# A change to a kernel

A Trainium2 kernel in raw Bass. Each change is traced through the code before it is run; then its result is given, and at the end why.

## The inputs

From the reference program:

~~~python
kernel_name = 'mk_perceiver_d1_seqx_r4_73dd31'
~~~

The reference program's inputs, by name, type and shape:

~~~text
x: float32 [1, 128, 512]
ctx_2048: float32 [1, 12544, 512]
mask_BxS2_ff1: float32 [1, 12544]
L0_xattn_Wq: float32 [512, 512]
L0_xattn_bq: float32 [512]
L0_xattn_Wk: float32 [512, 512]
L0_xattn_bk: float32 [512]
L0_xattn_Wv: float32 [512, 512]
L0_xattn_bv: float32 [512]
L0_xattn_Wqf: float32 [64, 32]
L0_xattn_Wkf: float32 [64, 32]
L0_xattn_Wo: float32 [512, 512]
L0_xattn_bo: float32 [512]
L0_attn_w_qkv: float32 [1536, 512]
L0_attn_w_swiglu: float32 [4096, 512]
L0_attn_w_out: float32 [512, 2048]
L0_ffn_w_router: float32 [2, 512]
L0_ffn_w_fc: float32 [2, 2048, 512]
L0_ffn_w_proj: float32 [2, 512, 2048]
~~~

## The kernel

This version passes the check below. Parts that the changes do not touch are left out, as marked.

~~~python
import concourse.bass as bass
from concourse import mybir
from contextlib import ExitStack
P = 128
D = 512
KC = D // P
NH = 16
HD = D // NH
FD = 64
NF = NH * FD
S_CTX = 12544
HALF = 256
# ... lines 13 to 17 left out
NT = S_CTX // P
GRP = P // HD
GF = GRP * FD
NPAIR = NF // P
# ... lines 22 to 28 left out
GK, GQ, GV = 0, 1, 2
GG, GU, GD = (3, 5, 7, 10), (4, 6, 8, 11), (9, 12, 13, 14)
GF_, GP = (15, 16, 17, 19, 21, 23, 25, 27), (18, 20, 22, 24, 26, 28, 29, 30)
NG = 31
NG_EARLY = 7
RAWS, HIS = 11, 8
EARLY = NG_EARLY * KC * D
# ... lines 36 to 45 stand in the diff
    ALU, ACT, AX = mybir.AluOpType, mybir.ActivationFunctionType, mybir.AxisListType
    ctx = ExitStack()
    with ctx:
        def sb(name, shape, dt=f32, where=ctx):
            return where.enter_context(nc.sbuf_tensor(name, shape, dt))
        def sem(name):
            return ctx.enter_context(nc.semaphore(name))
        scope = ExitStack()
        early = sb("early", [P, EARLY], f32, scope)
        scope.close()
        w_lo = [sb(f"w_lo{i}", [P, KC, D], f32r) for i in range(NG_EARLY)]
        x_sb = sb("x_sb", [P, D])
# ... lines 58 to 69 stand in the diff
        rms_eps = sb("rms_eps", [P, 1])
        ones = sb("ones", [P, PAIR])
        den = sb("den", [P, NH])
        rden = sb("rden", [P, NH])
        logit = sb("logit", [P, 8])
        w_router = sb("w_router", [P, KC, 2])
        phase = ExitStack()
# ... lines 77 to 84 left out
        keys_2 = sb("keys_2", [P, 2, NPAIR, CHUNK], f32r, phase)
        fb = sb("fb", [P, 2, 2, P], f32, phase)
        kf = sb("kf", [P, 2, NPAIR, P], f32, phase)
        kf_2 = sb("kf_2", [P, 2, NPAIR, 2, P], f32r, phase)
        v_2 = sb("v_2", [P, 2, NPAIR, 2, PAIR], f32r, phase)
        phase.close()
        kv_parts = sb("kv_parts", [P, NPAIR, 2, P])
        kv_k = sb("kv_k", [P, NPAIR, PAIR])
        ksum_k = sb("ksum_k", [P, NPAIR, PAIR])
# ... lines 94 to 102 left out
        x1 = sb("x1", [P, D])
        eq = sb("eq", [P, D])
        w_hi = [sb("w_hi0", [P, KC, D], f32r)]
        gate = sb("gate", [P, 2, D])
        hid = sb("hid", [P, 2, D])
        w_hi.append(sb("w_hi1", [P, KC, D], f32r))
        w_o = sb("w_o", [P, KC, D])
        w_hi.append(sb("w_hi2", [P, KC, D], f32r))
        raw_x = []
        def raw_slot(i):
            scope = ExitStack()
            raw_x.append(sb(f"raw{i}", [P, KC, D], f32, scope))
            scope.close()
# ... lines 116 to 118 left out
        w_hi += [sb("w_hi3", [P, KC, D], f32r), sb("w_hi4", [P, KC, D], f32r)]
        raw_slot(9)
        w_hi += [sb(f"w_hi{i}", [P, KC, D], f32r) for i in (5, 6, 7)]
        raw_slot(10)
        z1 = hid[:, 0, :]
        act_T = hid[:, 1, :].rearrange("p (k t) -> p k t", k=KC)
        def raw(g):
            r = g % RAWS
            if r < NG_EARLY:
                return early[:, r * KC * D:(r + 1) * KC * D].rearrange("p (k n) -> p k n", k=KC)
# ... lines 129 to 134 stand in the diff
        def staged(at, n):
            return early[:, STAGE + at:STAGE + at + n]
        wq = staged(0, KC * D).rearrange("p (k n) -> p k n", k=KC)
        wk_raw = staged(KC * D, KC * D).rearrange("p (m k n) -> p m k n", m=KC, k=KC)
        ctx_raw_b = early[:, 0:KC * HALF].rearrange("p (k t) -> p k t", k=KC)
# ... lines 140 to 149 left out
        f_ps = [bank("f_ps0"), bank("f_ps1")]
        kv_ps = ctx.enter_context(nc.psum_tensor("kv_ps", [P, NPAIR, 2, P], f32))
        kv_bank = [kv_ps[:, 2 * b:2 * b + 2, :, :].rearrange("p a b c -> p (a b c)") for b in range(4)]
        k_first = [k_bank, v_bank, kv_bank[2], kv_bank[3]]
        k_ps, v_ps = [k_bank[:, :], v_bank[:, :]], [kv_bank[1], kv_bank[2]]
# ... lines 155 to 161 stand in the diff
        ctxa_loaded = [sem("ctxa_loaded0"), sem("ctxa_loaded1")]
        bdk_loaded = sem("bdk_loaded")
        bias_loaded = sem("bias_loaded")
        wq_loaded = sem("wq_loaded")
        wv_loaded = sem("wv_loaded")
# ... lines 167 to 208 left out
        kf_lo_ready = sem("kf_lo_ready")
# ... lines 210 to 225 left out
        squares_ready = sem("squares_ready")
        gateq_ready = sem("gateq_ready")
        expk_ready = sem("expk_ready")
        wval_ready = sem("wval_ready")
        cum_done = sem("cum_done")
# ... lines 231 to 237 stand in the diff
        w_hi_ready = sem("w_hi_ready")
        w_lo_pool = sem("w_lo_pool")
        w_lo_dve = sem("w_lo_dve")
        group_used = sem("group_used")
        half_done = sem("half_done")
# ... lines 243 to 249 left out
        wk_parts = [slice(0, 1), slice(1, 2), slice(2, 4)]
        ctx0_parts = [(ctx_raw, slice(0, 2), 0), (ctx_raw, slice(2, 4), 0), (ctx_raw_b, slice(0, 2), HALF),
                      (ctx_raw_b, slice(2, 4), HALF)]
        def wait_loaded(eng, g):
            r = g % RAWS
            if g < NG_EARLY:
                eng.wait_ge(early_loaded, 16 * NPIECE)
# ... lines 257 to 265 stand in the diff
        def _(sp):
            def load_wk(i):
                sp.dma_start(wk_raw[:, wk_parts[i], :, :], wk_in[:, wk_parts[i], :, :]).then_inc(wk_loaded[i], 16)
            load_wk(0)
            for b in range(2):
                ks = ctx0_parts[b][1]
                sp.dma_start(ctx_raw[:, ks, :], ctx_in[0, :, ks, :]).then_inc(ctxa_loaded[b], 16)
# ... lines 273 to 300 left out
            def load_group(g):
                sp.dma_start(raw(g).rearrange("p (h k) n -> p h (k n)", h=2),
                             stream_in[2 * g:2 * g + 2, :, :].rearrange("h p f -> p h f")).then_inc(slot_loaded[g % RAWS], 16)
            sp.wait_ge(v_done, NT)
            sp.dma_start(w_o[:, :, :], wo_in).then_inc(wo_loaded, 16)
            sp.wait_ge(f_done, JOBS * NT)
            load_group(7)
            load_group(8)
            sp.wait_ge(kv_done, NT + 1)
# ... lines 310 to 312 left out
            for g in range(RAWS, NG):
                sp.wait_ge(group_used, g - RAWS + 1)
                load_group(g)
            for b in range(2):
                cols = slice(b * D // 2, (b + 1) * D // 2)
                sp.wait_ge(out_ready, b + 1)
                sp.dma_start(out[0, :, cols], hid[:, 0, cols]).then_inc(out_stored, 16)
            sp.wait_ge(out_stored, 32)
        @block.gpsimd
        def _(pool):
            pool.memset(half[:, :], -0.5).then_inc(consts_set, 1)
            pool.memset(ones[:, :], 1.0).then_inc(consts_set, 1)
            pool.memset(ksum_acc[:, :], 0.0).then_inc(consts_set, 1)
# ... lines 326 to 329 left out
            def split_ctx_low(g, s, t, raw=ctx_raw):
                pool.wait_ge(ctx_hi_ready, g - TILES + 1)
                cols = slice(t * P, (t + 1) * P)
                pool.tensor_tensor(ctx_lo[:, s, :, cols], raw[:, :, t % 2 * P:(t % 2 + 1) * P],
                                   ctx_hi[:, s, :, cols].bitcast(f32), ALU.subtract).then_inc(ctx_lo_ready, 1)
            def add_features(n, t, first=False):
                pool.wait_ge(kf_ready, n + 1)
                pool.wait_ge(consts_set, 3) if first else pool.wait_ge(ksum_added, n)
                pool.tensor_tensor(ksum_acc[:, :].rearrange("p (j f) -> p j f", f=P),
                                   ksum_acc[:, :].rearrange("p (j f) -> p j f", f=P), kf[:, t % 2, :, :], ALU.add)\
# ... lines 340 to 349 left out
            pool.tensor_tensor(wv_lo[:, KC // 2:KC, :], wv_raw[:, KC // 2:KC, :],
                               wv_hi[:, KC // 2:KC, :].bitcast(f32), ALU.subtract).then_inc(wv_lo_ready, 1)
            for t in range(TILES):
                split_ctx_low(TILES + t, 1, t, (ctx_raw, ctx_raw_b)[t // 2])
            for t in range(TILES):
                split_ctx_low(2 * TILES + t, 0, t)
                add_features(t, t, first=t == 0)
# ... lines 357 to 360 left out
            period(LAST - 2, 0, splits=LAST_TILES)
            period(LAST - 1, 1, splits=0)
            pool.wait_ge(k_done, KC * (LAST + 1))
            pool.memset(kv_k[:, :, :], 0.0).then_inc(kv_zero, 1)
            pool.memset(ksum_k[:, :, :], 0.0).then_inc(kv_zero, 1)
# ... lines 366 to 391 stand in the diff
            act.activation(stat[:, 31:32], half[:, :], ACT.Copy)
            act.dma_start(bias_cols[:, 0:KC], bq_in).then_inc(bias_loaded, 16)
            act.dma_start(bias_cols[:, KC:2 * KC], bk_in).then_inc(bias_loaded, 16)
            act.dma_start(bdk, bdk_in).then_inc(bdk_loaded, 16)
# ... lines 396 to 400 left out
            def split_tile_high(s, t, raw=ctx_raw):
                act.activation(ctx_hi[:, s, :, t * P:(t + 1) * P], raw[:, :, t % 2 * P:(t % 2 + 1) * P], ACT.Copy)\
                   .then_inc(ctx_hi_ready, 1)
            def keys_high(c, s, m, src, n):
                act.wait_ge(k_done, KC * c + m + 1)
                for h in range(2):
                    rows = slice(PAIR * h, PAIR * (h + 1))
                    act.activation(keys_2[rows, s, 2 * m + h, 0:n], src[rows, 0:n], ACT.Identity,
                                   bias=bias_cols[rows, KC + m:KC + m + 1]).then_inc(k_hi_ready, 1)
            def values_high(n, t, first, bank=v_bank):
                act.wait_ge(v_done, n + 1)
                if not first:
                    act.wait_ge(kv_done, n - 1)
                act.activation(v_2[:, t % 2, :, 0, :], bank[:, :].rearrange("p (j e) -> p j e", e=PAIR),
                               ACT.Copy).then_inc(v_hi_ready, 1)
            def features_share(n, i, first):
                job = JOBS * n + i
                act.wait_ge(f_done, job + 1)
                if not (first and i < 2):
                    act.wait_ge(fsum_ready, job - 1)
                act.activation(fb[:, i % 2, :, :], f_ps[i % 2][:, :].rearrange("p (j x f) -> p j x f", j=2, x=2)
                               [:, :, 1, :], ACT.Copy).then_inc(fb_ready, 1)
            def features_high(n, t):
                act.wait_ge(kf_ready, n + 1)
                act.activation(kf_2[:, t % 2, :, 0, :], kf[:, t % 2, :, :], ACT.Copy).then_inc(kf_hi_ready, 1)
            def features_high_last(b):
                act.wait_ge(kf_ready, NT + b)
                js = slice(b * NPAIR // 2, (b + 1) * NPAIR // 2)
                act.activation(kf_2[:, 1, js, 0, :], kf[:, 1, js, :], ACT.Copy).then_inc(kf_hi_ready, 1)
            def tile(n, t, first=False, keys=(), splits=()):
                features_share(n, 0, first and t == 0)
                if not (first and t == 0):
                    features_high(n - 1, t - 1)
                features_share(n, 1, first and t == 0)
                values_high(n, t, first)
# ... lines 436 to 453 left out
            def split_wk_high(i):
                act.wait_ge(wk_loaded[i], 16)
                act.activation(wk_hi[:, wk_parts[i], :, :], wk_raw[:, wk_parts[i], :, :], ACT.Copy).then_inc(wk_hi_ready, 1)
            def split_ctx0_high(i):
                raw, ks, at = ctx0_parts[i]
                act.activation(ctx_hi[:, 0, ks, at:at + HALF], raw[:, ks, :], ACT.Copy).then_inc(ctx0_hi_ready, 1)
# ... lines 460 to 469 left out
            act.activation(bd[:, 0, :], bdk, ACT.Copy).then_inc(bd_hi_ready, 1)
            act.wait_ge(bias_loaded, 32)
            for m in range(KC):
                keys_high(0, 0, m, k_first[m], CHUNK)
                if m == 0:
                    act.wait_ge(wv_loaded, 16)
                    act.activation(wv_hi[:, :, :], wv_raw, ACT.Copy).then_inc(wv_hi_ready, 1)
# ... lines 477 to 483 left out
            for t in range(TILES):
                tile(t, t, first=t < 2, keys=((1, 1, t, k_bank, CHUNK),), splits=((4 + t // 2, 0, t),))
            with act.Fori(1, LAST - 3, 2) as c:
                period(c, 1)
                period(c + 1, 0)
            period(LAST - 3, 1)
            period(LAST - 2, 0, splits=LAST_TILES)
# ... lines 491 to 503 stand in the diff
            weight_half(0, 0)
            tile_last(NT - 1, 1)
            weight_half(0, 1)
            for b in range(2):
# ... lines 508 to 511 left out
            for h in range(2):
                rows, cols = slice(FD * h, FD * (h + 1)), slice(HD * h, HD * (h + 1))
                last = act.activation(ksum_k[rows, :, cols],
                                      v_bank[rows, :].rearrange("p (j e) -> p j e", e=PAIR)[:, :, cols], ACT.Copy)
            last.then_inc(ksum_ready, 1)
            act.wait_ge(kv_done, NT)
            for b in range(2):
                act.activation(kv_parts[:, 2 * b:2 * b + 2, :, :], kv_ps[:, 2 * b:2 * b + 2, :, :], ACT.Copy)\
                   .then_inc(kv_left[0], 1)
            act.wait_ge(den_done, 1)
            act.activation(den[:, :], den_ps[:, :].rearrange("p (h e) -> p h e", h=NH)[:, :, 0], ACT.Copy)\
               .then_inc(den_left, 1)
            weight_half(1, 1)
            act.wait_ge(v_done, NT)
            act.wait_ge(f_done, JOBS * NT)
            for g in (2, 3, 4):
                weight_high(g)
            act.wait_ge(kv_done, NT + 1)
            for g in (5, 6):
                weight_high(g)
            def turned_high(n):
                for b in range(2):
# ... lines 534 to 547 stand in the diff
            act.wait_ge(rms_ready, 1)
            act.activation(wexp, k_ps[1], ACT.Exp, scale=stat[:, 10:11]).then_inc(expk_ready, 1)
            act.wait_ge(group_used, GQ + 1)
# ... lines 551 to 562 stand in the diff
                act.wait_ge(group_used, GG[n] + 1)
# ... lines 564 to 589 stand in the diff
                if n >= 2:
                    act.wait_ge(hid_ready, nd + n - 1)
                act.activation(gate[:, n % 2, :], k_ps[n % 2], ACT.Copy, scale=0.5)\
                   .then_inc(fc_half_ready, 1)
            act.wait_ge(logit_neg_ready, 1)
# ... lines 595 to 605 stand in the diff
                pe.matmul(out_ps, st_lo, mv_hi, start=start, stop=False, **kw)
                pe.matmul(out_ps, st_hi, mv_lo, start=False, stop=False, **kw)
                return pe.matmul(out_ps, st_hi, mv_hi, start=False, stop=stop, **kw)
            def keys_0(m, b, first=False):
                cols = slice(b * HALF, (b + 1) * HALF)
                for k in range(KC):
                    if first and k % 2 == 0:
                        pe.wait_ge(ctx0_lo_ready, 2 * b + k // 2 + 1)
                    last = three(k_first[m][:, cols], wk_hi[:, m, k, :], wk_lo[:, m, k, :], ctx_hi[:, 0, k, cols],
                                 ctx_lo[:, 0, k, cols], k == 0, k == KC - 1)
# ... lines 616 to 638 left out
            def values_last(n, s, t, jobs):
# ... lines 640 to 642 left out
                for k in range(KC):
                    value_step(n, s, t, k, k_bank if t else v_bank)
                    feature_job(*jobs[k])
                    if t == 1 and k in (1, 2):
                        if k == 1:
                            pe.wait_ge(v_lo_ready, NT - 1)
                            pe.wait_ge(ksum_added, NT - LAST_TILES)
                        feature_sums(0, k - 1)
            def values_0(jobs):
# ... lines 652 to 658 left out
                for j in range(NPAIR):
                    last = pe.matmul(kv_bank[j // 4][:, (j % 4) * P:(j % 4 + 1) * P], bdq[:, (j % 2) * P:(j % 2 + 1) * P],
# ... lines 661 to 665 left out
            def feature_job(c, s, n, t, i, first=False):
                if t == 0:
                    pe.wait_ge(k_lo_ready, 2 * (KC * c + i + 1))
                if not (first and t == 0 and i < 2):
                    pe.wait_ge(fsum_ready, JOBS * n + i - 1)
                for j in (2 * i, 2 * i + 1):
                    last = pe.matmul(f_ps[i % 2][:, (j % 2) * 2 * P:(j % 2 + 1) * 2 * P],
# ... lines 673 to 675 left out
            def key_values(n, t, first=False):
                pe.wait_ge(v_lo_ready, n + 1)
                pe.wait_ge(kf_lo_ready, n + 1)
                for j in range(NPAIR):
                    last = key_value(j, t, first and j % 2 == 0, False)
# ... lines 681 to 686 left out
            def feature_sums(part, b):
                for j in range(b * NPAIR // 2, (b + 1) * NPAIR // 2):
                    last = pe.matmul(v_bank[:, j * PAIR:(j + 1) * PAIR],
                                     kf[:, part - 1, j, :] if part else ksum_acc[:, j * P:(j + 1) * P], ones[:, :],
                                     start=part == 0 and j == 0, stop=part == LAST_TILES, skip_group_check=True)
                return last
            def period_0():
                for t in range(TILES):
# ... lines 695 to 703 left out
                    if t > 0:
                        key_values(t - 1, t + 1, first=t == 1)
# ... lines 706 to 712 left out
            def period_last(c, s):
# ... lines 714 to 719 left out
                for b in range(2):
                    pe.wait_ge(kf_ready, NT + b)
                    last = feature_sums(2, b)
                last.then_inc(ksumT_done, 1)
                pe.wait_ge(v_lo_ready, NT)
                for b in range(2):
                    pe.wait_ge(kf_lo_ready, NT + b)
                    for j in range(b * NPAIR // 2, (b + 1) * NPAIR // 2):
# ... lines 728 to 733 left out
            def transposes(ps, src):
                for k in range(KC):
                    last = pe.transpose(ps[:, k * P:(k + 1) * P], src[:, k * P:(k + 1) * P], ident[:, :])
# ... lines 737 to 742 left out
                                     stop=k == KC - 1)
                last.then_inc(o_done, 1)
            def wait_low(g, h):
                if (g, h) in DVE_PIECES:
                    pe.wait_ge(w_lo_dve, DVE_PIECES.index((g, h)) + 1)
# ... lines 748 to 758 stand in the diff
                        wait_low(g, k // 2)
                    pe.matmul(ps, x[:, k, :], low(g)[:, k, cols], start=False, stop=False)
            def lo_hi(g, ps, x, cols, stop, turned=0):
# ... lines 762 to 768 stand in the diff
                hi_hi(g, ps, act_hi, full, True, turned)
                hi_lo(g, ps, act_hi, full)
                lo_hi(g, ps, act_lo, full, True, turned).then_inc(group_used, 1)
            pe.wait_ge(consts_set, 3)
            keep_warm(3, ksum_acc[:, 0:P], ksum_acc[:, 0:D])
# ... lines 774 to 777 left out
            for m in range(KC):
                keys_0(m, 1, m == 0)
                if m == 0:
                    pe.wait_ge(ident_loaded, 16)
                    pe.wait_ge(z0_ready, 2)
                    transposes(f_ps[0], z0).then_inc(z0T_done, 1)
            pe.wait_ge(z0T_ready, 1)
            pe.wait_ge(wq_loaded, 32)
            for m in range(KC):
                for k in range(KC):
                    last = pe.matmul(f_ps[1][:, m * P:(m + 1) * P], wq[:, k, m * P:(m + 1) * P],
# ... lines 789 to 800 left out
            for j in range(NPAIR):
                last = pe.matmul(den_ps[:, j * PAIR:(j + 1) * PAIR], qf_T[:, j, :], ksum_k[:, j, :], start=True, stop=True)
            last.then_inc(den_done, 1)
            for part in range(2):
                for b in range(2):
                    pe.wait_ge(kv_left[b], part + 1)
                    for j in (4 * b + 2 * part, 4 * b + 2 * part + 1):
                        for x in range(2):
                            last = pe.matmul(f_ps[b][:, (j % 4) * P:(j % 4 + 1) * P], kv_parts[:, j, x, :], ident[:, :],
# ... lines 810 to 812 left out
            for j in range(NPAIR):
                if j % 4 == 0:
                    pe.wait_ge(kv_k_ready[j // 4], 1)
                last = pe.matmul(num_ps[:, j * PAIR:(j + 1) * PAIR], qf_T[:, j, :], kv_k[:, j, :],
                                 start=True, stop=True)
            last.then_inc(num_done, 1)
            def turn(n, src, ps):
                for b in range(2):
                    pe.wait_ge(act_ready, 2 * n - 1 + b)
                    for k in (0, 1):
                        last = pe.transpose(ps[b][:, k * P:(k + 1) * P], src[:, (2 * b + k) * P:(2 * b + k + 1) * P],
# ... lines 824 to 832 left out
            group(GK, k_ps[1], 2)
            group(GQ, k_ps[0])
            pe.wait_ge(tail_small_loaded, 16 * 4)
            pe.wait_ge(expk_ready, 1)
            pe.matmul(f_ps[0][:, :], tri[:, :], wexp, start=True, stop=True).then_inc(cum_done, 1)
            group(GV, v_ps[0])
            pe.wait_ge(wval_ready, 1)
            pe.matmul(f_ps[1][:, :], tri[:, :], wval, start=True, stop=True).then_inc(cum_done, 1)
            turn(3, att, turn_ps)
            def hidden_turn(n):
                pe.wait_ge(hid_ready, n + 1)
# ... lines 844 to 859 stand in the diff
            for n in range(nd + 2):
                if n < nd:
                    if n >= 2:
                        pe.wait_ge(hid_ready, n - 1)
                    group(GG[n], k_ps[n % 2], 0 if n else 3)
                    group(GU[n], v_ps[n % 2])
# ... lines 866 to 872 stand in the diff
                if n == 0:
                    hi_hi(GF_[0], k_ps[0], act_hi, full, True, 4)
                    hi_lo(GF_[0], k_ps[0], act_hi, full)
                    pe.wait_ge(actT_ready, 8)
                    pe.wait_ge(wr_ready, 1)
# ... lines 878 to 882 left out
                    lo_hi(GF_[0], k_ps[0], act_lo, full, True).then_inc(group_used, 1)
                elif n < 2 * nd:
                    if n >= 2:
                        pe.wait_ge(hid_ready, nd + n - 1)
                    group(GF_[n], k_ps[n % 2])
# ... lines 888 to 894 stand in the diff
            def link(ins):
                links[0] += 1
                ins.then_inc(chain, 1)
                dve.wait_ge(chain, links[0])
            halves = [slice(0, D // 2), slice(D // 2, D)]
            def moments_of(src):
                link(dve.bn_stats(stat[:, 0:6], src))
                link(dve.bn_aggr(stat[:, 6:8], stat[:, 0:6]))
                dve.tensor_scalar(stat[:, 8:9], stat[:, 7:8], LN_EPS, None, ALU.add).then_inc(var_ready, 1)
            def normed(n, dst, src, ready):
                dve.wait_ge(rstd_ready, n)
                for cols in halves:
                    dve.tensor_scalar(dst[:, cols], src[:, cols], stat[:, 6:7], stat[:, 8:9],
                                      ALU.subtract, ALU.mult).then_inc(ready, 1)
            def keys_low(c, s, m, src, n):
                for h in range(2):
                    dve.wait_ge(k_hi_ready, 2 * (KC * c + m) + h + 1)
                    rows, other = slice(PAIR * h, PAIR * (h + 1)), slice(PAIR * (1 - h), PAIR * (2 - h))
                    dve.scalar_tensor_tensor(
                        out=keys_2[other, s, 2 * m + h, 0:n], in0=src[rows, 0:n],
                        scalar=bias_cols[rows, KC + m:KC + m + 1],
                        in1=keys_2[rows, s, 2 * m + h, 0:n].bitcast(f32), op0=ALU.add, op1=ALU.subtract)\
                       .then_inc(k_lo_ready, 1)
            def values_low(n, t, bank=v_bank):
                dve.wait_ge(v_hi_ready, n + 1)
                dve.tensor_tensor(v_2[:, t % 2, :, 1, :], bank[:, :].rearrange("p (j e) -> p j e", e=PAIR),
                                  v_2[:, t % 2, :, 0, :].bitcast(f32), ALU.subtract).then_inc(v_lo_ready, 1)
            def features_sum(n, t, i, first):
                if i == 0 and not first:
                    dve.wait_ge(ksum_added, n - 1)
                    dve.wait_ge(kf_lo_ready, n - 1)
                dve.wait_ge(fb_ready, JOBS * n + i + 1)
                dve.tensor_tensor(kf[:, t % 2, 2 * i:2 * i + 2, :],
                                  f_ps[i % 2][:, :].rearrange("p (j x f) -> p j x f", j=2, x=2)[:, :, 0, :],
                                  fb[:, i % 2, :, :], ALU.add).then_inc(fsum_ready, 1)
# ... lines 930 to 934 left out
            def features_low(n, t):
                dve.wait_ge(kf_hi_ready, n + 1)
                dve.tensor_tensor(kf_2[:, t % 2, :, 1, :], kf[:, t % 2, :, :], kf_2[:, t % 2, :, 0, :].bitcast(f32),
                                  ALU.subtract)\
                   .then_inc(kf_lo_ready, 1)
            def features_low_last(b):
                js = slice(b * NPAIR // 2, (b + 1) * NPAIR // 2)
                dve.wait_ge(kf_hi_ready, NT + b)
                dve.tensor_tensor(kf_2[:, 1, js, 1, :], kf[:, 1, js, :], kf_2[:, 1, js, 0, :].bitcast(f32),
                                  ALU.subtract).then_inc(kf_lo_ready, 1)
            def masked_features_last(b):
                js = slice(b * NPAIR // 2, (b + 1) * NPAIR // 2)
                dve.tensor_scalar(kf[:, 1, js, :], kf[:, 1, js, :], 0.0, mask[:, NT - 1:NT], ALU.max, ALU.mult)\
                   .then_inc(kf_ready, 1)
            def tile(n, t, first=False, keys=()):
                features_sum(n, t, 0, first)
                if not (first and t == 0):
                    features_low(n - 1, t - 1)
                features_sum(n, t, 1, False)
                if first and t == 0:
# ... lines 955 to 974 left out
            def queries_out():
                for b in range(2):
                    dve.wait_ge(qf_done, b + 1)
                    dve.tensor_scalar(qf_T[:, 4 * b:4 * b + 4, :], kv_bank[b].rearrange("p (k t) -> p k t", k=4),
                                      0.0, None, ALU.max).then_inc(qf_ready, 1)
            def wk_low(i):
                dve.wait_ge(wk_hi_ready, i + 1)
                dve.tensor_tensor(wk_lo[:, wk_parts[i], :, :], wk_raw[:, wk_parts[i], :, :],
                                  wk_hi[:, wk_parts[i], :, :].bitcast(f32), ALU.subtract).then_inc(wk_lo_ready, 1)
            def ctx0_low(i):
                raw, ks, at = ctx0_parts[i]
                dve.wait_ge(ctx0_hi_ready, i + 1)
                dve.tensor_tensor(ctx_lo[:, 0, ks, at:at + HALF], raw[:, ks, :],
                                  ctx_hi[:, 0, ks, at:at + HALF].bitcast(f32), ALU.subtract).then_inc(ctx0_lo_ready, 1)
# ... lines 989 to 999 left out
            dve.tensor_tensor(bd[:, 1, :], bdk, bd[:, 0, :].bitcast(f32), ALU.subtract)\
# ... lines 1001 to 1004 left out
            dve.tensor_copy(z0_T, f_ps[0][:, :].rearrange("p (k t) -> p k t", k=KC)).then_inc(z0T_ready, 1)
            dve.wait_ge(wv_hi_ready, 1)
            dve.tensor_tensor(wv_lo[:, 0:KC // 2, :], wv_raw[:, 0:KC // 2, :],
                              wv_hi[:, 0:KC // 2, :].bitcast(f32), ALU.subtract).then_inc(wv_lo_ready, 1)
# ... lines 1009 to 1011 left out
            for m in range(KC):
                last = dve.tensor_scalar(q_T[:, m, :], f_ps[1][:, m * P:(m + 1) * P], bias_cols[:, m:m + 1],
                                         None, ALU.add)
# ... lines 1015 to 1017 left out
            for t in range(TILES):
                tile(t, t, first=t < 2, keys=((1, 1, t, k_bank, CHUNK),))
# ... lines 1020 to 1024 left out
            period(LAST - 1, 1, keys=HALF)
            for t in range(LAST_TILES):
                tile_last(NT - LAST_TILES + t, t)
            dve.wait_ge(fsum_ready, JOBS * NT)
            for b in range(2):
                masked_features_last(b)
            for b in range(2):
                features_low_last(b)
            dve.wait_ge(kv_done, NT + 1)
            for b in (2, 3):
                dve.tensor_copy(kv_parts[:, 2 * b:2 * b + 2, :, :], kv_ps[:, 2 * b:2 * b + 2, :, :])\
                   .then_inc(kv_left[1], 1)
            dve.wait_ge(kv_zero, 2)
            for b in range(2):
                dve.wait_ge(kvT_done, b + 1)
                parts = f_ps[b][:, :].rearrange("p (j x e) -> p j e x", j=4, x=2)
                for h in range(2):
                    rows, cols = slice(FD * h, FD * (h + 1)), slice(HD * h, HD * (h + 1))
                    last = dve.tensor_reduce(kv_k[rows, 4 * b:4 * b + 4, cols], parts[rows, :, cols, :], AX.X, ALU.add)
                last.then_inc(kv_k_ready[b], 1)
            dve.wait_ge(den_left, 1)
            link(dve.tensor_scalar(rden[:, :], den[:, :], DEN_EPS, None, ALU.add))
            link(dve.reciprocal(rden[:, :], rden[:, :]))
# ... lines 1048 to 1050 left out
                return a.unsqueeze(2).to_broadcast([P, NH, HD])
            dve.wait_ge(bv_den_ready, 1)
            dve.wait_ge(num_done, 1)
            link(dve.tensor_tensor(att[:, :], num_ps, att[:, :], ALU.add))
            for b in range(2):
                a = by_head(att[:, :])[:, b * NH // 2:(b + 1) * NH // 2, :]
                dve.tensor_tensor(a, a, per_head(rden[:, :])[:, b * NH // 2:(b + 1) * NH // 2, :], ALU.mult)\
                   .then_inc(act_ready, 1)
            def low_pieces(a, b):
                for g, h in DVE_PIECES[a:b]:
                    low_half(dve, g, h).then_inc(w_lo_dve, 1)
            def turned(n):
                for b in range(2):
                    ks, src = slice(2 * b, 2 * b + 2), turn_ps[b][:, 0:2 * P].rearrange("p (k t) -> p k t", k=2)
                    if n == 1:
                        dve.wait_ge(actT_done, b + 1)
                        dve.tensor_copy(act_T[:, ks, :], src).then_inc(actT_ready, 1)
                    else:
# ... lines 1069 to 1074 stand in the diff
                for b, cols in enumerate(halves):
                    wait(b)
                    link(dve.tensor_tensor(x1[:, cols], x1[:, cols], ps[b], ALU.add))
                    link(dve.bn_stats(moments[:, b, :], x1[:, cols]))
                link(dve.bn_aggr(stat[:, 6:8], moments[:, :, :].rearrange("p b s -> p (b s)")))
                for cols in halves:
                    dve.tensor_scalar(att[:, cols], x1[:, cols], stat[:, 6:7], None, ALU.subtract).then_inc(act_ready, 1)
            centered(o_ps, lambda b: dve.wait_ge(o_done, b + 1))
            dve.tensor_scalar(stat[:, 8:9], stat[:, 7:8], LN_EPS, None, ALU.add)
            link(dve.tensor_scalar(stat[:, 9:10], stat[:, 7:8], 1.0 + RMS_EPS, RMS_EPS * LN_EPS, ALU.mult, ALU.add))
            dve.tensor_scalar(rms_eps[:, :], stat[:, 9:10], RMS_EPS, None, ALU.mult).then_inc(var_ready, 1)
            turned(2)
            dve.wait_ge(rstd_ready, 2)
            link(dve.tensor_scalar(z1, x1[:, :], stat[:, 6:7], stat[:, 8:9], ALU.subtract, ALU.mult))
            link(dve.tensor_tensor(x1[:, :], x1[:, :], z1, ALU.add))
# ... lines 1090 to 1096 stand in the diff
            dve.wait_ge(group_used, GV + 1)
            dve.scalar_tensor_tensor(out=wval, in0=v_ps[0], scalar=stat[:, 9:10], in1=wexp, op0=ALU.mult, op1=ALU.mult)\
               .then_inc(wval_ready, 1)
            dve.wait_ge(gateq_ready, 1)
            link(dve.tensor_tensor(rcum, rcum, eq[:, :], ALU.mult))
            dve.wait_ge(cum_done, 2)
            for cols in halves:
# ... lines 1104 to 1121 stand in the diff
                    if b == 0:
                        dve.wait_ge(half_done, 1 if g == GD[-1] else 2)
# ... lines 1124 to 1132 stand in the diff
            dve.wait_ge(logit_done, 1)
            dve.wait_ge(rstd_ready, 3)
            dve.tensor_tensor(stat[:, 13:14], stat[:, 8:9], stat[:, 8:9], ALU.mult)
            link(dve.tensor_scalar(logit[:, 0:2], v_ps[0][:, 0:2], stat[:, 8:9], None, ALU.mult))
            link(dve.tensor_reduce(logit[:, 2:3], logit[:, 0:2], AX.X, ALU.max))
            dve.tensor_scalar(logit[:, 2:3], logit[:, 2:3], -1.0, None, ALU.mult).then_inc(logit_neg_ready, 1)
            dve.wait_ge(expl_ready, 1)
            link(dve.tensor_reduce(logit[:, 5:6], logit[:, 3:5], AX.X, ALU.add))
            link(dve.reciprocal(logit[:, 5:6], logit[:, 5:6]))
            link(dve.tensor_scalar(logit[:, 3:5], logit[:, 3:5], logit[:, 5:6], stat[:, 13:14], ALU.mult, ALU.mult))
            link(dve.tensor_tensor(logit[:, 6:7], logit[:, 3:4], logit[:, 4:5], ALU.is_ge))
            link(dve.tensor_scalar(logit[:, 7:8], logit[:, 6:7], -1.0, 1.0, ALU.mult, ALU.add))
            link(dve.tensor_tensor(logit[:, 6:8], logit[:, 6:8], logit[:, 3:5], ALU.mult))
            for n in range(2 * nd):
                e = n // nd
                dve.wait_ge(fc_half_ready, n + 1)
                h = gate[:, n % 2, :]
# ... lines 1150 to 1159 stand in the diff
def kernel(**inputs):
    import numpy as np
    import concourse.bacc as bacc
    from concourse.bass_utils import run_bass_kernel_spmd
    a = {k: np.asarray(v) for k, v in inputs.items()}
# ... lines 1165 to 1177 left out
    stream = [None] * NG
    for gs, ws in (((GQ, GK, GV), [by_in(w) for w in (wq, wk, wv)]),
                   (GG, [by_in(w) for w in np.split(w_g, len(GG))]), (GU, [by_in(w) for w in np.split(w_u, len(GU))]),
                   (GD, [w_out[:, n * KC:(n + 1) * KC] for n in range(len(GD))]), (GF_, fc), (GP, proj)):
        for g, w in zip(gs, ws):
            stream[g] = w.reshape(P, 2, PIECE).transpose(1, 0, 2)
    arrays = {
        "x": a["x"][0],
        "ctx": a["ctx_2048"][0].reshape(NH_CTX, HALF, KC, P).transpose(0, 3, 2, 1),
        "mask": a["mask_BxS2_ff1"][0].reshape(NT, P).T,
# ... lines 1188 to 1210 left out
~~~

## The check

Each version is built for the chip and then run in the instruction-level simulator with its race detector on. The run must end, and the outputs must be finite and agree with the reference within bounds. A version can fail by a data race, a semaphore race, a deadlock, NaN or inf, wrong values, a read of memory that it has not written, or a refusal by the build. The simulator fills memory that was never written with NaN and refuses most reads of bytes that still belong to an earlier tile.

## Change 1, to the kernel above

~~~diff
--- before.py
+++ after.py
@@ -36,10 +36,9 @@
 PIECE = 1024
 NPIECE = EARLY // PIECE
 STAGE = EARLY - 8 * PIECE
-POOL_PIECES = [(g, h) for g in range(NG_EARLY) for h in range(2)] + [(g, 1) for g in range(NG_EARLY, NG)]
-EXPERT_HIGH = [(23,), (24,), (25, 26), (27,), (28, 29), (30,), (), ()]
-POOL_LN3 = POOL_PIECES.index((17, 1))
-DVE_PIECES = [(g, 0) for g in range(NG_EARLY, NG)]
+SPLIT = [GK, GQ, GV, GG[0], GU[0], GG[1], GU[1], GG[2], GU[2], GG[3], GU[3], *GF_]
+POOL_PIECES = [(GG[0], 0), (GG[0], 1)]
+DVE_PIECES = [(g, h) for g in SPLIT for h in range(2) if (g, h) not in POOL_PIECES]
 def perceiver_kernel(nc, x_in, ctx_in, mask_in, wq_in, bq_in, wk_in, bk_in, wv_in, bv_in, bdq_in, bdk_in,
                      bo_in, wo_in, wr_in, stream_in, ident_in, tri_in, out):
     f32, f32r = mybir.dt.float32, mybir.dt.float32r
@@ -58,12 +57,9 @@
         ident = sb("ident", [P, P])
         mask = sb("mask", [P, NT])
         bias_cols = sb("bias_cols", [P, 2 * KC])
-        scope = ExitStack()
-        qf_T = sb("qf_T", [P, NPAIR, P], f32, scope)
-        ksum_acc = sb("ksum_acc", [P, NF], f32, scope)
-        scope.close()
-        hid_hi = [sb(f"hid_hi{i}", [P, KC, P], f32r) for i in range(2)]
-        hid_lo = [sb(f"hid_lo{i}", [P, KC, P], f32r) for i in range(2)]
+        qf_T = sb("qf_T", [P, NPAIR, P])
+        ksum_acc = sb("ksum_acc", [P, NF])
+        hid_T2 = [ksum_acc[:, i * D:(i + 1) * D].rearrange("p (k t) -> p k t", k=KC) for i in range(2)]
         stat = sb("stat", [P, 32])
         moments = sb("moments", [P, 2, 6])
         half = sb("half", [P, 1])
@@ -129,6 +125,8 @@
             return raw_x[r - NG_EARLY][:, :, :]
         def low(g):
             return w_lo[g % RAWS]
+        def high(g):
+            return w_hi[SPLIT.index(g) % HIS]
         wexp = kv_parts[:, 0:2, :, :].rearrange("p j x f -> p (j x f)")
         wval = kv_parts[:, 2:4, :, :].rearrange("p j x f -> p (j x f)")
         rcum = kv_parts[:, 4:6, :, :].rearrange("p j x f -> p (j x f)")
@@ -155,7 +153,7 @@
         turn_ps = [kv_bank[3], f_ps[1]]
         o_ps = [v_bank[:, 0:D // 2], kv_bank[1][:, 0:D // 2]]
         num_ps, den_ps = kv_bank[0], v_bank
-        down_ps, half_ps = kv_bank[0], [kv_bank[3][:, 0:D // 2], f_ps[1][:, 0:D // 2]]
+        half_ps = [kv_bank[0][:, 0:D // 2], kv_bank[3][:, 0:D // 2]]
         x_loaded = sem("x_loaded")
         ident_loaded = sem("ident_loaded")
         wk_loaded = [sem(f"wk_loaded{i}") for i in range(3)]
@@ -231,7 +229,6 @@
         gateg_ready = sem("gateg_ready")
         hid_ready = sem("hid_ready")
         hidT_done = sem("hidT_done")
-        hidT_hi_ready = sem("hidT_hi_ready")
         hidT_ready = sem("hidT_ready")
         act_hi_ready = sem("act_hi_ready")
         slot_loaded = [sem(f"slot_loaded{i}") for i in range(RAWS)]
@@ -257,9 +254,9 @@
             else:
                 eng.wait_ge(slot_loaded[r], 16 * (g // RAWS + (r >= NG_EARLY)))
         def low_half(eng, g, h):
-            eng.wait_ge(w_hi_ready, 2 * g + h + 1)
+            eng.wait_ge(w_hi_ready, 2 * SPLIT.index(g) + h + 1)
             ks = slice(2 * h, 2 * h + 2)
-            return eng.tensor_tensor(low(g)[:, ks, :], raw(g)[:, ks, :], w_hi[g % HIS][:, ks, :].bitcast(f32),
+            return eng.tensor_tensor(low(g)[:, ks, :], raw(g)[:, ks, :], high(g)[:, ks, :].bitcast(f32),
                                      ALU.subtract)
         block = ctx.enter_context(nc.Block())
         @block.sync
@@ -366,26 +363,21 @@
             def low_pieces(a, b):
                 for g, h in POOL_PIECES[a:b]:
                     low_half(pool, g, h).then_inc(w_lo_pool, 1)
-            pool.wait_ge(kf_lo_ready, NT + 1)
-            low_pieces(0, 2)
             pool.wait_ge(tail_small_loaded, 16 * 4)
             pool.wait_ge(den_left, 1)
             pool.tensor_tensor(att[:, :].rearrange("p (h e) -> p h e", h=NH),
                                bv[:, :].rearrange("p (h e) -> p h e", h=NH),
                                den[:, :].unsqueeze(2).to_broadcast([P, NH, HD]), ALU.mult).then_inc(bv_den_ready, 1)
-            low_pieces(2, 6)
             rstd(2, 8, 2)
             for i in range(2):
-                low_pieces(6 + i, 7 + i)
                 pool.wait_ge(squares_ready, i + 1)
                 pool.tensor_tensor(stat[:, 10 + i:11 + i], stat[:, 10 + i:11 + i], rms_eps[:, :], ALU.add)\
                     .then_inc(square_eps, 1)
                 pool.wait_ge(square_eps, i + 1)
                 pool.tensor_tensor(stat[:, 10 + i:11 + i], stat[:, 10 + i:11 + i], half[:, 0:1], ALU.pow)\
                     .then_inc(rms_ready, 1)
-            low_pieces(8, POOL_LN3)
+                low_pieces(i, i + 1)
             rstd(3, 8, 1)
-            low_pieces(POOL_LN3, len(POOL_PIECES))
         @block.scalar
         def _(act):
             act.wait_ge(consts_set, 1)
@@ -491,13 +483,13 @@
             period(LAST - 1, 1, splits=0, keys=HALF)
             def weight_high(g):
                 wait_loaded(act, g)
-                if g >= HIS:
-                    act.wait_ge(group_used, g - HIS + 1)
+                if SPLIT.index(g) >= HIS:
+                    act.wait_ge(group_used, SPLIT[SPLIT.index(g) - HIS] + 1)
                 for h in range(2):
                     weight_half(g, h)
             def weight_half(g, h):
                 ks = slice(2 * h, 2 * h + 2)
-                act.activation(w_hi[g % HIS][:, ks, :], raw(g)[:, ks, :], ACT.Copy).then_inc(w_hi_ready, 1)
+                act.activation(high(g)[:, ks, :], raw(g)[:, ks, :], ACT.Copy).then_inc(w_hi_ready, 1)
             act.wait_ge(early_loaded, 16 * NPIECE)
             tile_last(NT - 2, 0)
             act.wait_ge(v_done, TILES * LAST)
@@ -534,14 +526,10 @@
                     act.wait_ge(actT_done, 2 * n - 1 + b)
                     act.activation(act_hi[:, 2 * b:2 * b + 2, :], turn_ps[b][:, 0:2 * P].rearrange("p (k t) -> p k t", k=2),
                                    ACT.Copy).then_inc(act_hi_ready, 1)
-            def hidden_high(n):
-                act.wait_ge(hidT_done, n + 1)
-                act.activation(hid_hi[n % 2][:, :, :], f_ps[n % 2][:, :].rearrange("p (k t) -> p k t", k=KC), ACT.Copy)\
-                   .then_inc(hidT_hi_ready, 1)
             turned_high(2)
             act.wait_ge(tail_small_loaded, 16 * 4)
             act.activation(wr_hi[:, :, :], w_router[:, :, :], ACT.Copy).then_inc(wr_hi_ready, 1)
-            weight_high(7)
+            weight_high(GG[2])
             act.wait_ge(group_used, GK + 1)
             act.activation(eq[:, :], k_ps[1], ACT.Square, scale=D ** -0.5, accum_out=stat[:, 10:11])\
                .then_inc(squares_ready, 1)
@@ -551,12 +539,12 @@
             act.wait_ge(squares_ready, 1)
             act.activation(eq[:, :], k_ps[0], ACT.Square, scale=D ** -0.5, accum_out=stat[:, 11:12])\
                .then_inc(squares_ready, 1)
-            weight_high(8)
+            weight_high(GU[2])
             act.wait_ge(squares_ready, 2)
             act.wait_ge(rms_ready, 2)
             act.activation(eq[:, :], k_ps[0], ACT.Sigmoid, scale=stat[:, 11:12]).then_inc(gateq_ready, 1)
-            weight_high(9)
-            weight_high(10)
+            weight_high(GG[3])
+            weight_high(GU[3])
             turned_high(3)
             nd = DFF // D
             for n in range(nd):
@@ -564,26 +552,8 @@
                 if n >= 2:
                     act.wait_ge(hid_ready, n - 1)
                 act.activation(gate[:, n % 2, :], k_ps[n % 2], ACT.Sigmoid).then_inc(gateg_ready, 1)
-                if n == 0:
-                    weight_high(11)
-                    weight_high(12)
-                if n == 1:
-                    weight_high(13)
-                    hidden_high(0)
-                    weight_high(14)
-                if n == 2:
-                    weight_high(15)
-                    hidden_high(1)
-                    weight_high(16)
-                    weight_high(17)
-                if n == 3:
-                    weight_high(18)
-                    hidden_high(2)
-                    weight_high(19)
-                    weight_high(20)
-                    hidden_high(3)
-            weight_high(21)
-            weight_high(22)
+                for g in GF_[2 * n:2 * n + 2]:
+                    weight_high(g)
             turned_high(4)
             def expert_high(n):
                 act.wait_ge(group_used, GF_[n] + 1)
@@ -595,11 +565,6 @@
             act.activation(logit[:, 3:5], logit[:, 0:2], ACT.Exp, bias=logit[:, 2:3]).then_inc(expl_ready, 1)
             for n in range(2 * nd):
                 expert_high(n)
-                if n >= 1:
-                    hidden_high(nd + n - 1)
-                for g in EXPERT_HIGH[n]:
-                    weight_high(g)
-            hidden_high(3 * nd - 1)
         @block.tensor
         def _(pe):
             def three(out_ps, st_hi, st_lo, mv_hi, mv_lo, start, stop, **kw):
@@ -748,11 +713,11 @@
                 else:
                     pe.wait_ge(w_lo_pool, POOL_PIECES.index((g, h)) + 1)
             def hi_hi(g, ps, x, cols, start, turned=0):
-                pe.wait_ge(w_hi_ready, 2 * g + 2)
+                pe.wait_ge(w_hi_ready, 2 * SPLIT.index(g) + 2)
                 for k in range(KC):
                     if turned and k % 2 == 0:
                         pe.wait_ge(act_hi_ready, 2 * (turned - 2) + 1 + k // 2)
-                    pe.matmul(ps, x[:, k, :], w_hi[g % HIS][:, k, cols], start=start and k == 0, stop=False)
+                    pe.matmul(ps, x[:, k, :], high(g)[:, k, cols], start=start and k == 0, stop=False)
             def hi_lo(g, ps, x, cols):
                 for k in range(KC):
                     if k % 2 == 0:
@@ -762,7 +727,7 @@
                 for k in range(KC):
                     if turned and k % 2 == 0:
                         pe.wait_ge(actT_ready, 2 * turned - 1 + k // 2)
-                    last = pe.matmul(ps, x[:, k, :], w_hi[g % HIS][:, k, cols], start=False, stop=stop and k == KC - 1)
+                    last = pe.matmul(ps, x[:, k, :], high(g)[:, k, cols], start=False, stop=stop and k == KC - 1)
                 return last
             full = slice(0, D)
             def group(g, ps, turned=0):
@@ -844,16 +809,15 @@
                 if n >= 2:
                     pe.wait_ge(hidT_ready, n - 1)
                 transposes(f_ps[n % 2], hid[:, n % 2, :]).then_inc(hidT_done, 1)
-            def hidden_down(n, g, first, before_last, last_one):
-                x_hi, x_lo = hid_hi[n % 2], hid_lo[n % 2]
-                pe.wait_ge(hidT_hi_ready, n + 1)
-                for b in range(2) if last_one else (0,):
-                    ps, cols = (half_ps[b], slice(b * D // 2, (b + 1) * D // 2)) if last_one else (down_ps, full)
-                    hi_hi(g, ps, x_hi, cols, first or last_one)
-                    hi_lo(g, ps, x_hi, cols)
-                    pe.wait_ge(hidT_ready, n + 1)
-                    last = lo_hi(g, ps, x_lo, cols, before_last or last_one)
-                    if last_one and b == 0:
+            def hidden_down(n, g, first, last_one):
+                w = raw(g)
+                wait_loaded(pe, g)
+                pe.wait_ge(hidT_ready, n + 1)
+                for b, k in ([(b, k) for b in range(2) for k in range(KC)] if last_one else
+                             [(b, k) for k in range(KC) for b in range(2)]):
+                    last = pe.matmul(half_ps[b], hid_T2[n % 2][:, k, :], w[:, k, b * D // 2:(b + 1) * D // 2],
+                                     start=first and k == 0, stop=last_one and k == KC - 1)
+                    if last_one and (b, k) == (0, KC - 1):
                         last.then_inc(half_done, 1)
                 last.then_inc(group_used, 1)
             nd = DFF // D
@@ -866,7 +830,7 @@
                 if 1 <= n <= nd:
                     hidden_turn(n - 1)
                 if n >= 2:
-                    hidden_down(n - 2, GD[n - 2], n == 2, n == nd, n == nd + 1)
+                    hidden_down(n - 2, GD[n - 2], n == 2, n == nd + 1)
             keep_warm(1)
             turn(4, att, turn_ps)
             for n in range(2 * nd + 2):
@@ -888,7 +852,7 @@
                 if 1 <= n <= 2 * nd:
                     hidden_turn(nd + n - 1)
                 if n >= 2:
-                    hidden_down(nd + n - 2, GP[n - 2], n == 2, n == 2 * nd, n == 2 * nd + 1)
+                    hidden_down(nd + n - 2, GP[n - 2], n == 2, n == 2 * nd + 1)
         @block.vector
         def _(dve):
             links = [0]
@@ -1069,6 +1033,7 @@
                         dve.wait_ge(act_hi_ready, 2 * (n - 2) + b + 1)
                         dve.tensor_tensor(act_lo[:, ks, :], src, act_hi[:, ks, :].bitcast(f32), ALU.subtract)\
                            .then_inc(actT_ready, 1)
+            low_pieces(1, 2)
             turned(1)
             link(dve.tensor_tensor(x1[:, :], x_sb[:, :], bo[:, :], ALU.add))
             def centered(ps, wait):
@@ -1090,7 +1055,7 @@
             dve.wait_ge(wr_hi_ready, 1)
             dve.tensor_tensor(wr_lo[:, :, :], w_router[:, :, :], wr_hi[:, :, :].bitcast(f32), ALU.subtract)\
                .then_inc(wr_ready, 1)
-            low_pieces(0, 1)
+            low_pieces(3, 6)
             dve.wait_ge(cum_done, 1)
             link(dve.tensor_scalar(rcum, f_ps[0][:, :], CUM_EPS, None, ALU.add))
             link(dve.reciprocal(rcum, rcum))
@@ -1104,18 +1069,17 @@
                 dve.tensor_tensor(att[:, cols], f_ps[1][:, cols], rcum[:, cols], ALU.mult).then_inc(act_ready, 1)
             turned(3)
             def hidden_turned(n):
-                dve.wait_ge(hidT_hi_ready, n + 1)
-                dve.tensor_tensor(hid_lo[n % 2][:, :, :], f_ps[n % 2][:, :].rearrange("p (k t) -> p k t", k=KC),
-                                  hid_hi[n % 2][:, :, :].bitcast(f32), ALU.subtract).then_inc(hidT_ready, 1)
+                dve.wait_ge(hidT_done, n + 1)
+                dve.tensor_copy(hid_T2[n % 2], f_ps[n % 2][:, :].rearrange("p (k t) -> p k t", k=KC)).then_inc(hidT_ready, 1)
             nd = DFF // D
-            low_pieces(1, 2)
+            low_pieces(6, 10)
             for n in range(nd):
                 dve.wait_ge(gateg_ready, n + 1)
                 e = gate[:, n % 2, :]
                 link(dve.tensor_tensor(e, k_ps[n % 2], e, ALU.mult))
                 dve.wait_ge(group_used, GU[n] + 1)
                 dve.tensor_tensor(hid[:, n % 2, :], v_ps[n % 2], e, ALU.mult).then_inc(hid_ready, 1)
-                low_pieces(2 + 2 * n, 4 + 2 * n)
+                low_pieces(10 + 4 * n, 14 + 4 * n)
                 hidden_turned(n)
             def half_wait(g):
                 def wait(b):
@@ -1124,9 +1088,6 @@
                     else:
                         dve.wait_ge(group_used, g + 1)
                 return wait
-            dve.wait_ge(group_used, GD[-2] + 1)
-            link(dve.tensor_tensor(x1[:, :], x1[:, :], down_ps, ALU.add))
-            low_pieces(10, 11)
             centered(half_ps, half_wait(GD[-1]))
             dve.tensor_scalar(stat[:, 8:9], stat[:, 7:8], LN_EPS, None, ALU.add).then_inc(var_ready, 1)
             turned(4)
@@ -1150,10 +1111,8 @@
                 link(dve.tensor_tensor(h, k_ps[n % 2], h, ALU.max))
                 dve.scalar_tensor_tensor(out=hid[:, n % 2, :], in0=h, scalar=logit[:, 6 + e:7 + e], in1=h,
                                          op0=ALU.mult, op1=ALU.mult).then_inc(hid_ready, 1)
-                low_pieces(11 + 2 * n, 13 + 2 * n)
+                low_pieces(26 + 2 * n, 28 + 2 * n)
                 hidden_turned(nd + n)
-            dve.wait_ge(group_used, GP[-2] + 1)
-            link(dve.tensor_tensor(x1[:, :], x1[:, :], down_ps, ALU.add))
             for b, cols in enumerate(halves):
                 half_wait(GP[-1])(b)
                 dve.tensor_tensor(hid[:, 0, cols], x1[:, cols], half_ps[b], ALU.add).then_inc(out_ready, 1)
~~~

### Trace

1. The diff, in order.
 - Constants: `SPLIT` lists 19 groups, `POOL_PIECES` is two pieces of group 3, and `DVE_PIECES` is every other half of `SPLIT`.
 - SBUF: `qf_T` and `ksum_acc` become permanent, `hid_hi`/`hid_lo` go, and `hid_T2` is a view of `ksum_acc`.
 - `high(g)` picks a `w_hi` slot by `SPLIT` position.
 - PSUM: `down_ps` goes; `half_ps` becomes `kv_bank[0]` and `kv_bank[3]`.
 - `hidT_hi_ready` goes.
 - `low_half` waits on the `SPLIT` position.
 - Pool: the early `low_pieces` calls go; one piece stays in each trip of the RMS loop.
 - Act: `weight_high` is reindexed and reordered; `hidden_high` goes.
 - PE: `hi_hi`/`lo_hi` use `high`; `hidden_down` multiplies fp32 `hid_T2` by `raw(g)`.
 - DVE: `low_pieces` ranges change, `hidden_turned` becomes a copy, and the two `down_ps` adds go.

2. SBUF. `qf_T` is 8*128*4 = 4 KiB and `ksum_acc` is 1024*4 = 4 KiB. The removed `hid_hi`/`hid_lo` were 4 tiles of 2 KiB over the same region. Nothing grows.

3. Does `high(g)` agree with the increments of `w_hi_ready`? Act's printed order is 0, 1, then 2, 3, 4, 5, 6, 7, 8, 10, 11, and then `GF_` two at a time: 15, 16, 17, 19, 21, 23, 25, 27. That is `SPLIT`. (Half (1,0) falls in left-out lines, which the change does not touch.) Group 8 is position 8 and waits `group_used` >= 1; group 15 is position 11 and waits >= 4; group 27 is position 18 and waits `SPLIT[10]+1` = 12. Each wait covers the previous owner of the slot. This closes.

4. Is raw weight data ready for `hidden_down`? `wait_loaded(pe, g)` gives, for g=9, 16*(0+1)=16; for g=12, 16*1=16; for g=18 (r=7), 16*2=32; for g=22 (r=0), 32. These match the loads per slot. The refill waits `group_used, g - RAWS + 1`, and `hidden_down` increments `group_used` on its last matmul. The slot cannot be refilled early.

5. PSUM for `half_ps`: the two accumulations alternate between different banks, so `start` in one does not clear the other's bits. On the last trip all of b=0 precedes b=1 and `half_done` releases `kv_bank[0]` while PE writes `kv_bank[3]`. The Trainium skill's PSUM page puts collisions within one bank and quadrant, so these two do not meet. `turn_ps[0]` is also `kv_bank[3]`, but PE has already waited on `act_hi_ready` and `actT_ready` for that turn.

6. Does every low piece have a producer? The list runs: 0:(0,0), 1:(0,1), 2:(1,0), 3:(1,1), 4:(2,0), 5:(2,1), 6:(4,0), 7:(4,1), 8:(5,0), 9:(5,1), and so on to 35:(27,1). The DVE calls are `low_pieces(1, 2)`, `low_pieces(3, 6)`, `low_pieces(6, 10)`, then `10 + 4 * n, 14 + 4 * n` for n=0..3 (10 to 26), then `26 + 2 * n, 28 + 2 * n` (26 to 36, then empty slices). Indices 0 and 2 are in no call. Pool's list holds only (3,0) and (3,1).

7. Could a left-out line make them? `low_pieces` is defined on DVE just before `turned`, and every DVE line after that definition is printed or in a hunk. The old calls, 0-1, 1-2, 2-10, 10-11, 11-27, covered the old 24 pieces entirely. The hunk offsets (-36 before the added line, -35 after) leave no room for another. So the increments of `w_lo_dve` are short by two for all pieces after index 2.

8. Run the waits. `wait_low` needs `DVE_PIECES.index((g, h)) + 1`.
 - After `low_pieces(1, 2)` the semaphore is 1.
 - PE in `group(GK, k_ps[1], 2)`: (0,0) needs 1 and passes; the half it reads was not subtracted. `w_lo0` lies on the bytes of `early`, whose raw weights are there, so the bytes are initialised but wrong.
 - (0,1) needs 2. DVE goes on through `centered`, `turned(2)`, `rstd_ready` 2 and `wr_hi_ready`, none of which needs group GK. Then `low_pieces(3, 6)` makes pieces 3, 4, 5, whose `w_hi_ready` waits of 4, 5, 6 are met by Act's early splits. The semaphore reaches 4.
 - Group GQ needs 3 and 4: it passes.

9. Group GV is next on PE, after the first `cum_done` matmul. In `hi_lo`, (2,0) is index 4 and needs `w_lo_dve` >= 5. The value is 4. DVE meanwhile passes `dve.wait_ge(cum_done, 1)`, computes `rcum`, and stops at `dve.wait_ge(group_used, GV + 1)`, that is 3. PE raises `group_used` to 3 only on the last matmul of GV. The next DVE pieces, `low_pieces(6, 10)`, stand after that wait, after `cum_done` 2 and `turned(3)`.

10. Could another engine break the cycle? Only DVE's `low_pieces` increments `w_lo_dve`; Pool increments `w_lo_pool`. Act's remaining work (`weight_high(11)` waits `group_used` 3) depends on GV too. No increment can arrive: PE waits for DVE and DVE for PE.

11. Remaining places. Does the view `hid_T2` collide with the readers of `ksum_acc`? The printed reader is `feature_sums` part 0, long before, with the chain `ksumT_done` and later steps ahead of any `hidden_turned`; the body of `keep_warm` is left out. Writing `hid_T2[n % 2]` at n=2 follows `hid_ready` of trip 2, yet whether `hidden_down(0)` has read it depends on PE order: `hidden_turn(2)` is issued after `hidden_turn(1)` and `hidden_down(0)`, and DVE waits `hidT_done` 3. It closes by PE's program order, which the Trainium skill states for matmuls.

12. Weighing: the wrong low halves of groups 0 and 1 would give wrong values, but the run is not expected to reach an output. The stall at GV is certain on every schedule, because it is a count of 4 against 5. A refusal of the unsubtracted halves by the build is conceivable but nothing printed shows one. The forecast is a hang.

Verdict before the run: it deadlocks (chance of passing: 3 in 100).

### Result

The version read memory that it had not written, or went out of bounds.

~~~text
RuntimeError: Attempt to read data for sbuf tensor w_lo0 (id: 7) accessed memory that's potentially conflicting with
  - early (line 49, 
~~~

## Trying a fix

Step 6 found it: pieces 0 and 2, `(0, 0)` and `(1, 0)`, are in no call, so PE reads `w_lo0` where `early` still owns bytes. The message is cut after `line 49`. Separately, `weight_high(27)` precedes `turned_high(4)`, yet its load waits for `group_used` 17.

~~~diff
--- before.py
+++ after.py
@@ -553,5 +553,5 @@
                     act.wait_ge(hid_ready, n - 1)
                 act.activation(gate[:, n % 2, :], k_ps[n % 2], ACT.Sigmoid).then_inc(gateg_ready, 1)
-                for g in GF_[2 * n:2 * n + 2]:
+                for g in GF_[:-1][2 * n:2 * n + 2]:
                     weight_high(g)
             turned_high(4)
@@ -566,4 +566,6 @@
             for n in range(2 * nd):
                 expert_high(n)
+                if n == 1:
+                    weight_high(GF_[-1])
         @block.tensor
         def _(pe):
@@ -1034,5 +1036,5 @@
                         dve.tensor_tensor(act_lo[:, ks, :], src, act_hi[:, ks, :].bitcast(f32), ALU.subtract)\
                            .then_inc(actT_ready, 1)
-            low_pieces(1, 2)
+            low_pieces(0, 2)
             turned(1)
             link(dve.tensor_tensor(x1[:, :], x_sb[:, :], bo[:, :], ALU.add))
@@ -1056,5 +1058,5 @@
             dve.tensor_tensor(wr_lo[:, :, :], w_router[:, :, :], wr_hi[:, :, :].bitcast(f32), ALU.subtract)\
                .then_inc(wr_ready, 1)
-            low_pieces(3, 6)
+            low_pieces(2, 6)
             dve.wait_ge(cum_done, 1)
             link(dve.tensor_scalar(rcum, f_ps[0][:, :], CUM_EPS, None, ALU.add))
~~~

The DVE ranges now cover 0 to 36 in order, so `w_lo_dve` reaches 6 before GV needs it. Group 27 is split after `expert_high(1)`, where `group_used` is already 17; before, Act would have held back `turned_high(4)`, on which groups 15 and 16 depend. It stays last in `SPLIT`, and DVE needs it only in expert trip 4. The remaining risk is left-out code, such as the body of `keep_warm`, and accuracy. Chance of passing: 83 in 100.

The patched version passed the check.

The pass confirms the four edits together, not on a chip; neither the second hang nor its mend was run alone. The patch cures the fault: the two missing halves are now computed and counted. It keeps the move to DVE and gives up only the splitting of group 27 before `turned_high(4)`. By the printed waits DVE could also make pieces 0 and 1 right after `features_low_last`, if `low_pieces` were defined there; that was not run.

## Why change 1 failed

The check's own rule decides the case: most reads of bytes that still belong to an earlier tile are refused, this matmul's read of `w_lo0` among them, whatever a counting semaphore allows. One count says how many pieces were made, not which: piece (0,1) raises `w_lo_dve` to 1, which is all that (0,0) asks for. Before the change, Pool's `low_pieces(0, 2)` wrote both halves of group 0 first.

For the second fault, a wait for a load must not stand in front of work on the same engine that the load's own release needs. This follows from the printed waits.

A chip would be harmed too: by the code, old bytes enter the product as the low part, and PE and DVE then stall at GV (not run).

The trace in hindsight. Step 8 reached the faulty read and then dismissed it: "so the bytes are initialised but wrong". It assumed that old contents make a read legal, although `scope.close()` before `w_lo` shows that `early` is the earlier tile. Step 12 repeated the error with "nothing printed shows one". The GV stall of steps 9 and 10, 4 against 5, recounts correctly, but it comes after the GK read; no run reached it, and in the patched version the count is 6 by then.

Step 3 ended Act's order with "This closes" after checking only the owners of the `w_hi` slots, and step 4 checked load counts and early refills for `hidden_down`. Neither asked whether the load that each `weight_high` waits for can happen by then, so both missed group 27, whose load comes only after group 16 is used. Step 11 calls `feature_sums` the printed reader of `ksum_acc`, but Pool's printed `add_features` reads it too; `feature_sums` waits for its `ksum_added` first, so nothing turned on this.

To carry over. When a list of split pieces is reassigned between engines, check that the index ranges of the calls cover it without a gap, and treat a skipped piece in a buffer laid over a closed tile as a refused read, even where a counting semaphore lets the reader pass. When loads are waited for in a new order, check that nothing queued behind the wait is needed to release the load.
